# A change to a kernel

A Trainium2 kernel in raw Bass. Each change is traced through the code before it is run; then its result is given, and at the end why.

## The inputs

From the reference program:

~~~python
kernel_name = 'mk_gnn_preln_d4_gnn_r8_d6eeb2'
~~~

The reference program's inputs, by name, type and shape:

~~~text
x: float32 [1250, 512]
src: int32 [21250]
dst: int32 [21250]
edge_attr_128: float32 [21250, 128]
edge_weight: float32 [21250]
edge_weight1: float32 [21250, 1]
L0_gnn_W_self: float32 [512, 512]
L0_gnn_W_neigh: float32 [512, 512]
L0_gnn_bias: float32 [512]
L0_gnn_gamma: float32 [512]
L0_gnn_beta: float32 [512]
L1_gnn_W1: float32 [512, 256]
L1_gnn_b1: float32 [256]
L1_gnn_W2: float32 [256, 512]
L1_gnn_b2: float32 [512]
L2_gnn_W1: float32 [512, 640]
L2_gnn_b1: float32 [512]
L2_gnn_W2: float32 [512, 512]
L2_gnn_b2: float32 [512]
L2_gnn_W_ih: float32 [1536, 512]
L2_gnn_W_hh: float32 [1536, 512]
L2_gnn_b_ih: float32 [1536]
L2_gnn_b_hh: float32 [1536]
L2_gnn_gamma: float32 [512]
L2_gnn_beta: float32 [512]
L2_gnn_run_mean: float32 [512]
L2_gnn_run_var: float32 [512]
L3_gnn_W: float32 [512, 512]
L3_gnn_b: float32 [512]
~~~

## The kernel

This version passes the check below. Parts that the changes do not touch are left out, as marked.

~~~python
from contextlib import ExitStack
import numpy as np
import concourse.bass as bass
from concourse import mybir
F32 = mybir.dt.float32
I32 = mybir.dt.int32
F32R = mybir.dt.float32r
BF16 = mybir.dt.bfloat16
ALU = mybir.AluOpType
ACT = mybir.ActivationFunctionType
AX_X = mybir.AxisListType.X
P = 128
N = 1250
E = 21250
D = 512
DH = 256
DE = 128
NT = -(-N // P)
KT = D // P
# ... lines 20 to 24 left out
PAIR = 2 * P
CELLS = NT * NT
CELL_PAIRS = (E + CELLS * (PAIR - 1)) // PAIR
CELL_PAIRS = -(-CELL_PAIRS // 4) * 4
CELL_CHUNKS = 2 * CELL_PAIRS
DST_PAIRS = -(-((E + NT * (PAIR - 1)) // PAIR) // 4) * 4
DST_CHUNKS = 2 * DST_PAIRS
AW = CELLS * P
# ... lines 33 to 42 left out
def build_gnn(nc, x_in, src_in, dst_in, attr_in, w_in, w1_in, w_self, w_neigh, b0, gamma0, beta0,
              w1_1, b1_1, w2_1, b2_1, w1_2, b1_2, w2_2, b2_2, w_ih, w_hh, b_ih, b_hh,
# ... lines 45 to 50 left out
    wt_dram = {n: nc.dram_tensor("wt_" + n, (P, KT * D), F32, kind="Internal").ap() for n in wt_names}
    c_dram = [nc.dram_tensor(f"c{k}", (P, D), F32, kind="Internal").ap() for k in range(3)]
    h0_dram = nc.dram_tensor("h0", (P, NT * D), F32, kind="Internal").ap()
    ys_dram = nc.dram_tensor("ys", (P, NT * D), F32, kind="Internal").ap()
    adj3_dram = nc.dram_tensor("adj3", (P, AW), F32, kind="Internal").ap()
    w1e_dram = nc.dram_tensor("wt_w1e", (P, D), F32, kind="Internal").ap()
    with ExitStack() as ctx:
        def sb(name, shape, dt=F32):
            return ctx.enter_context(nc.sbuf_tensor(name, shape, dt))
        def sem(name):
            return ctx.enter_context(nc.semaphore(name))
# ... lines 62 to 68 left out
        h3 = parts3[:, 0:2 * NT * D].rearrange("p (a s f) -> p a s f", a=2, s=NT)
        a3 = parts3[:, 2 * NT * D:].rearrange("p (b a s d) -> p b a s d", b=2, a=2, s=NT)
        arena = sb("arena", [P, 2 * AW + 3 * NT * D])
        adj = arena[:, 0:2 * AW]
        matrices = arena[:, 0:3 * AW].rearrange("p (m f) -> p m f", m=3)
        nodes = arena[:, 2 * AW:].rearrange("p (a t d) -> p a t d", a=3, t=NT)
        xs = nodes[:, 0]
        h = nodes[:, 1]
        g = arena[:, 2 * AW + 2 * NT * D:]
        ws = sb("ws", [P, 2, KT, D])
# ... lines 79 to 88 left out
        ones = sb("ones", [P, 1])
# ... lines 90 to 94 left out
        deg = sb("deg", [P, 2 * NT])
# ... lines 96 to 99 left out
        places_at = sb("places_at", [1, CELL_PAIRS + DST_PAIRS], I32)
        cell_at = places_at[:, 0:CELL_PAIRS]
        dst_at = places_at[:, CELL_PAIRS:]
        gidx = sb("gidx", [P, GROUP], I32)
        cring = tiles[:, 3, 0:COL * 4].rearrange("p (c w) -> p c w", c=COL)
        pb = [ctx.enter_context(nc.psum_tensor(f"pb{n}", [P, 512], F32)) for n in range(8)]
        adj3 = adj.rearrange("p (m c d) -> p m c d", m=2, c=CELLS)
        wst = g[:, 0:2 * KT * 640].rearrange("p (b k f) -> p b k f", b=2, k=KT)
# ... lines 108 to 115 left out
        assert 2 * SW + B1 * THIRD <= 2 * AW and B2 * J <= B1 * THIRD
        xf = xs.rearrange("p t d -> p (t d)")
# ... lines 118 to 144 left out
        assert GROUP * P + GROUP // 2 * 3 * P <= arena.shape[1] - 3 * AW
        spare = arena[:, 3 * AW:]
# ... lines 147 to 149 left out
        deg_parts = spare[:, 0:2 * NT * P].rearrange("p (m t d) -> p m t d", m=2, t=NT)
        def ohd(k, n):
            return ohd_a[:, k:k + n] if k < 4 else ohd_b[:, k - 4:k - 4 + n]
        hf = h.rearrange("p t d -> p (t d)")
        w2_raw = hf[:, 0:KT * D].rearrange("p (k f) -> p k f", k=KT)
        m_out = hf[:, KT * D:2 * KT * D].rearrange("p (k f) -> p k f", k=KT)
        b2_wide = hf[:, 2 * KT * D:2 * KT * D + D].rearrange("p (k f) -> p k f", k=KT)
        c_out = hf[:, 2 * KT * D + D:2 * KT * D + 2 * D]
        b2_col = vec[:, 0, 0:KT]
        early = adj[:, 0:6 * D].rearrange("p (b f) -> p b f", b=6)
        he, ye = early[:, 0:4], early[:, 4:6]
        agg0 = g[:, 2048:2048 + 2 * D].rearrange("p (b f) -> p b f", b=2)
        aggT0 = g[:, 3072:3072 + 2 * D].rearrange("p (b k n) -> p b k n", b=2, k=KT)
        y0 = g[:, 4096:4096 + 2 * D].rearrange("p (b f) -> p b f", b=2)
        hT = tiles[:, 0:2].rearrange("p b (k n) -> p b k n", k=KT)
        g1 = g[:, 0:NT * DH].rearrange("p (t f) -> p t f", t=NT)
        x1 = g[:, NT * DH:2 * NT * DH].rearrange("p (t f) -> p t f", t=NT)
        a1 = tiles[:, 2, :].rearrange("p (b f) -> p b f", b=2)
        a1T = tiles[:, 3, :].rearrange("p (b k n) -> p b k n", b=2, k=2)
        y1 = tiles[:, 0:2]
        w1_sb = ws[:, 1].rearrange("p k f -> p (k f)")[:, 0:KT * DH].rearrange("p (k f) -> p k f", k=KT)
        w2_sb = ws[:, 1].rearrange("p k f -> p (k f)")[:, KT * DH:KT * DH + 2 * D].rearrange("p (k f) -> p k f", k=2)
        r2 = g.rearrange("p (t f) -> p t f", t=NT)
        gru_w = adj[:, 4 * (D + P):4 * (D + P) + 6 * KT * D].rearrange("p (b k f) -> p b k f", b=6, k=KT)
        acur = [4 * (D + P) + 6 * KT * D]
# ... lines 175 to 186 left out
        h2T = rows[:, 0:2].rearrange("p b (k n) -> p b k n", k=KT)
# ... lines 188 to 195 left out
        adj_part3 = adj[:, at3:at3 + 2 * NT * P].rearrange("p (b s d) -> p b s d", b=2, s=NT)
        b1_v, bx_v, by_v, bz_v, bw_v, cr_v, cz_v, cn_v = (vec2[:, k] for k in range(8))
        sc_v, sh_v = free[:, 0:D], free[:, D:2 * D]
# ... lines 199 to 216 left out
        for_act, act_read = sem("for_act"), sem("act_read")
        for_dve, dve_read = sem("for_dve"), sem("dve_read")
# ... lines 219 to 221 left out
        cells_loaded = sem("cells_loaded")
        e_loaded = [sem(f"e_loaded{k}") for k in range(2)]
        e_ready = sem("e_ready")
        e_scattered = [sem(f"e_scattered{k}") for k in range(COL)]
        x_free = sem("x_free")
# ... lines 227 to 233 stand in the diff
        b2_loaded, b2_ready = sem("b2_loaded"), sem("b2_ready")
        xe_loaded = [sem(f"xe_loaded{k}") for k in range(NT)]
        he_ready = sem("he_ready")
        he_stored = [sem(f"he_stored{k}") for k in range(4)]
        ye_stored = [sem(f"ye_stored{k}") for k in range(2)]
        h0_loaded = [sem(f"h0_loaded{k}") for k in range(2)]
        ys_loaded = [sem(f"ys_loaded{k}") for k in range(2)]
        y_used = sem("y_used")
        high3, low3 = sem("high3"), sem("low3")
        p_loaded, w3_loaded = sem("p_loaded"), sem("w3_loaded")
        h_ready = sem("h_ready")
        w_loaded = sem("w_loaded")
# ... lines 246 to 257 left out
        gate_in, gate_out = sem("gate_in"), sem("gate_out")
# ... lines 259 to 261 left out
                  ("neigh", 0), ("self", 0)]
        PREFIX2_AFTER = 8
        act_jobs = []
        for n, (name, third) in enumerate(blocks):
            act_jobs += [("w", n, k) for k in range(5 if n == 0 else KT)]
# ... lines 267 to 273 stand in the diff
        act_jobs += h1_jobs + [("a1T", t) for t in range(NT)]
        act_jobs += [("h2T", t) for t in range(NT)]
# ... lines 276 to 293 stand in the diff
        ROOT = numbered(root_jobs)
        A_LOW3 = [1] + [NT + 1 + t for t in range(1, NT)]
        wj = {b: A[("w", b, KT - 1 if b else 4)] + 1 for b in range(len(blocks))}
        raw_src = {"w1h": w1_2, "ih0": w_ih, "ih1": w_ih, "ih2": w_ih, "hh0": w_hh, "hh1": w_hh,
                   "hh2": w_hh, "w3": w_3, "self": w_self, "neigh": w_neigh}
        def act_bank(job):
            return pb[A[job] % 4]
        def dve_bank(job):
            return pb[4 + V[job] % 4]
# ... lines 303 to 305 left out
        def store_weights(sp, n):
            sp.wait_ge(act_read, wj[n])
            if n == 0:
                sp.dma_start(w1e_dram, tiles[:, 0]).then_inc(wt_stored[0], 16)
            sp.dma_start(wt_dram[blocks[n][0]], ws[:, n % 2].rearrange("p k f -> p (k f)")).then_inc(wt_stored[n % 2], 16)
        @block.sync
        def _(sp):
# ... lines 313 to 320 left out
            for k in range(KT):
# ... lines 322 to 326 left out
            part = zd // 6
            dz = dst_rows.rearrange("(p c) w -> p (c w)", p=P)
            for k in range(6):
                sp.dma_start(dz[:, k * part:(k + 1) * part], h.rearrange("p t d -> p (t d)")[:, 0:part]).then_inc(zeroed, 16)
            for n, (name, third) in enumerate(blocks):
                if n >= 2:
                    sp.wait_ge(for_act, wj[n - 2])
# ... lines 334 to 342 left out
                if blocks[n - 2][0][0:2] == "ih":
                    gate = blocks[n - 2][1]
                    sp.wait_ge(act_read, A[("c", gate)] + 1)
# ... lines 346 to 352 left out
            for t in range(NT):
                n = P if t + 1 < NT else LAST
                sp.dma_start(xs[0:n, t], x_in[t * P:t * P + n, :]).then_inc(xe_loaded[t], 16)
            for t in range(1, NT + 2):
                if t <= NT:
                    sp.wait_ge(he_ready, t)
                    sp.dma_start(h0_dram[:, (t - 1) * D:t * D], he[:, (t - 1) % 4]).then_inc(he_stored[(t - 1) % 4], 16)
                if t >= 2:
# ... lines 361 to 368 stand in the diff
                         cell_rows.rearrange("(p c) w -> p (c w)", p=P)[:, 0:CELL_CHUNKS * 4]).then_inc(cells_loaded, 16)
            edge_v = attr_in[0:JV * P, :].rearrange("(p j) f -> p j f", j=JV)
# ... lines 371 to 391 stand in the diff
                    sp.wait_ge(adj3_stored[0], 16)
                sp.dma_start(xs[:, t], x_in[t * P:(t + 1) * P, :]).then_inc(loaded, 16)
            sp.dma_start(xs[0:LAST, NT - 1], x_in[(NT - 1) * P:N, :]).then_inc(loaded, 16)
            turns = J // COL
            def edge_turn(i, last):
# ... lines 397 to 412 left out
            sp.wait_ge(for_dve, V[("y0", NT - 1)] + 1)
            sp.dma_start(ws[:, 0].rearrange("p k f -> p (k f)"), wt_dram["w1h"]).then_inc(p_loaded, 16)
            sp.wait_ge(h_ready, NT)
            sp.dma_start(vec[:, 0, 0:DH], b1_1.rearrange("(a f) -> a f", a=1).to_broadcast([P, DH])).then_inc(vec_loaded, 16)
            sp.dma_start(vec[:, 1], b2_1.rearrange("(a f) -> a f", a=1).to_broadcast([P, D])).then_inc(vec_loaded, 16)
            sp.wait_ge(for_dve, V[("a1", NT - 1)] + 1)
            sp.dma_start(b1_v, b1_2.rearrange("(a f) -> a f", a=1).to_broadcast([P, D])).then_inc(b1_loaded, 16)
            for v, row in ((bx_v, b_ih[0:D]), (by_v, b_ih[D:2 * D]), (bz_v, b_ih[2 * D:3 * D]),
                           (bw_v, b_hh[2 * D:3 * D]), (sc_v, gamma2), (sh_v, beta2)):
# ... lines 422 to 425 left out
            sp.wait_ge(h_ready, 2 * NT)
            sp.dma_start(vec[:, 0], b_hh[0:D].rearrange("(a f) -> a f", a=1).to_broadcast([P, D])).then_inc(vec2_loaded, 16)
            sp.dma_start(vec[:, 1], b_hh[D:2 * D].rearrange("(a f) -> a f", a=1).to_broadcast([P, D])).then_inc(vec2_loaded, 16)
            for t in range(NT):
                sp.wait_ge(dve_read, V[("p2", t)] + 1)
# ... lines 431 to 450 left out
            sp.dma_start(ws[:, 1].rearrange("p k f -> p (k f)"), wt_dram["w3"]).then_inc(w3_loaded, 16)
            sp.wait_ge(sums_added, DST_PAIRS)
            def load_adj3(t):
                sp.dma_start(adj_part3[:, t % 2], adj3_dram.rearrange("p (t s d) -> p t s d", t=NT, s=NT)[:, t]
                             ).then_inc(adj3_loaded[t % 2], 16)
            load_adj3(0)
            load_adj3(1)
            for t in range(2, NT):
                sp.wait_ge(low3, A_LOW3[t - 2])
                load_adj3(t)
            for t in range(NT):
                n = P if t + 1 < NT else LAST
                sp.wait_ge(x_done, t + 1)
                sp.dma_start(out[t * P:t * P + n, :], xs[0:n, t]).then_inc(stored, 16)
            sp.wait_ge(stored, 16 * NT)
        @block.gpsimd
        def _(pool):
# ... lines 468 to 488 left out
            nc.gpsimd.memset(ones[:], 1.0).then_inc(const_ready, 1)
            pool.wait_ge(zeroed, 16 * 7)
            pool.wait_ge(b2_loaded, 16 * KT)
            passed()
            nc.gpsimd.tensor_copy(b2_wide, b2_col.unsqueeze(2).to_broadcast([P, KT, P])).then_inc(b2_ready, 1)
            def cell_turn(i):
                for q in range(2):
                    c = slice(4 * q, 4 * q + 4)
# ... lines 497 to 506 left out
            for part in range(3):
                pool.wait_ge(order_ready[0], part + 1)
                first = part * (THIRD // COL)
                if part == 0:
                    cell_turn(0)
                    first = 1
                with pool.Fori(first, (part + 1) * (THIRD // COL)) as i:
                    cell_turn(i)
            pool.wait_ge(cells_loaded, 16)
            def weights_turn(i):
                for q in range(4):
# ... lines 518 to 520 left out
                    nc.gpsimd.tensor_tensor(hot[:, :, 1:3], hot[:, :, 0:1].to_broadcast([P, 2, 2, P]),
                                            cellm[:, bass.ds(GROUP * i + 2 * q, 2), 2:4].unsqueeze(3).to_broadcast([P, 2, 2, P]),
                                            ALU.mult).then_inc(weighted, 1)
# ... lines 524 to 529 left out
            def edge_turn(i, last):
                for q in range(2):
                    c = slice(4 * q, 4 * q + 4)
# ... lines 533 to 548 left out
            pool.wait_ge(h_ready, 2 * NT)
# ... lines 550 to 567 left out
        def _(act):
            def copy_job(job, dst, src=None):
                act.wait_ge(for_act, A[job] + 1)
                b = act_bank(job)
                nc.scalar.copy(dst, b[:, 0:src] if src else b[:]).then_inc(act_read, 1)
            for n in range(len(blocks)):
# ... lines 574 to 576 left out
                elif m >= 0:
                    act.wait_ge(for_act, A[("c", blocks[m][1])] + 1)
                for k in range(KT):
                    copy_job(("w", n, k), ws[:, n % 2, k])
                if n == 0:
                    copy_job(("w", 0, 4), tiles[:, 0])
                if blocks[n][0][0:2] == "ih":
# ... lines 584 to 586 left out
                    for k in range(KT):
                        copy_job(("m", gate, k), m_out[:, k])
                    copy_job(("c", gate), c_out)
            def flat(t4):
                return t4.rearrange("p k n -> p (k n)")
            def one_hot_sources():
                def turn(i):
                    for q in range(4):
                        at_least(act, block_done, 4 * i + q - 3)
                        for k in (2 * q, 2 * q + 1):
                            ins = nc.scalar.activation(ohs[:, k], iota1[:], ACT.Abs,
                                                       bias=cellm[:, bass.ds(GROUP * i + k, 1), 0:1].rearrange("p a w -> p (a w)"))
                        ins.then_inc(src_distance, 1)
# ... lines 600 to 605 left out
            def root(job, ap):
                act.wait_ge(square_ready, ROOT[job] + 1)
# ... lines 608 to 611 left out
            for t in range(NT):
                if t >= 2:
                    act.wait_ge(for_dve, V[("ys", t - 2)] + 1)
                copy_job(("hsT", t), flat(hT[:, t % 2]))
                if t + 2 < NT:
                    root(("he", t + 2), one_rstd[:])
            act.wait_ge(cells_loaded, 16)
            act.wait_ge(for_act, wj[len(blocks) - 1])
            one_hot_sources()
# ... lines 621 to 638 stand in the diff
                    root(("y0", NT - 1), one_rstd[:])
                if n == 9:
                    root(("h1", NT - 1), rstd[:, NT - 1:NT])
                if kind == "g1":
                    act.wait_ge(for_act, A[("g1", t)] + 1)
                    nc.scalar.activation(g1[:, t], act_bank(("g1", t))[:, 0:DH], ACT.Copy,
                                         scale=dinv[:, t:t + 1]).then_inc(act_read, 1)
                else:
# ... lines 647 to 656 stand in the diff
            act.wait_ge(for_dve, V[("a1", NT - 1)] + 1)
            for t in range(NT):
                if t >= 2:
                    act.wait_ge(for_dve, V[("p2", t - 2)] + 1)
                copy_job(("h2T", t), flat(h2T[:, t % 2]))
# ... lines 662 to 665 left out
            def turned_copy(c, k):
                act.wait_ge(turned, c + 1)
                at_least(act, edge_mm, c - 3)
                nc.scalar.copy(erowT[:, k % 4], pb[k % 2][:, 0:P]).then_inc(turned_read, 1)
# ... lines 670 to 693 left out
                turn(i, False)
            turn(DST_CHUNKS // GROUP - 1, True)
            root("bn", vec[:, 1])
            def copies(t):
                if t >= 2:
# ... lines 699 to 704 stand in the diff
                    copies(t + 1)
# ... lines 706 to 731 stand in the diff
                at_least(pe, act_read, A[job] - 3)
                return act_bank(job)
            def to_dve(job):
                at_least(pe, dve_read, V[job] - 3)
                return dve_bank(job)
            def turn_tile(job, tile):
                b = to_act(job)
                k = tile.shape[-1] // P
                for q in range(k):
                    ins = nc.tensor.transpose(b[:, q * P:(q + 1) * P], tile[:, q * P:(q + 1) * P], ident[:])
                ins.then_inc(for_act, 1)
            def sort_products(job, cols):
                b = to_dve(job)
                nc.tensor.matmul(b[:, 0:cols], tri, ptot[:, 0:cols], start=True, stop=True)
                nc.tensor.matmul(b[:, 128:128 + cols], onesq, ptot[:, 0:cols], start=True, stop=True).then_inc(for_dve, 1)
            def linear(job, parts, wide):
                b, done = (to_dve(job), for_dve) if job in V else (to_act(job), for_act)
                n = sum(x.shape[1] for x, _ in parts)
                m = 0
                for x, w in parts:
                    for k in range(x.shape[1]):
                        ins = nc.tensor.matmul(b[:, 0:wide], x[:, k], w[:, k], start=m == 0, stop=m == n - 1)
                        m += 1
                ins.then_inc(done, 1)
            def turn_weights(n):
                pe.wait_ge(raw_loaded[n % 2], 16 * (n // 2 + 1))
                for k in range(5 if n == 0 else KT):
                    b = to_act(("w", n, k))
                    f = (k * P) % 640
                    for o in range(KT):
                        ins = nc.tensor.transpose(b[:, o * P:(o + 1) * P], wst[:, n % 2, o, f:f + P], ident[:])
                    ins.then_inc(for_act, 1)
            pe.wait_ge(const_ready, 10)
            pe.wait_ge(totals_ready, 1)
            sort_products("prefix1", B1)
            for n in range(len(blocks)):
                turn_weights(n)
                if n == PREFIX2_AFTER:
                    pe.wait_ge(totals_ready, 2)
                    sort_products("prefix2", B2)
                if blocks[n][0][0:2] == "ih":
# ... lines 773 to 775 left out
                    pe.wait_ge(act_read, wj[n])
                    for k in range(KT + 1):
                        job = ("m", gate, k) if k < KT else ("c", gate)
                        b = to_act(job)
                        for o in range(KT):
                            left = w2_raw[:, o, k * P:(k + 1) * P] if k < KT else b2_wide[:, o]
                            ins = nc.tensor.matmul(b[:], left, ws[:, n % 2, o], start=o == 0, stop=o == KT - 1)
                        ins.then_inc(for_act, 1)
            pe.wait_ge(sorted_all, 1)
            b = to_dve("tables")
            nc.tensor.matmul(b[0:1, 0:P], tabf[:, 0:1], ident[:], start=True, stop=True)
            nc.tensor.matmul(b[0:1, P:2 * P], tabf[:, 1:2], ident[:], start=True, stop=True)
            nc.tensor.matmul(b[0:1, 2 * P:3 * P], tabf[:, 2:3], ident[:], start=True, stop=True).then_inc(for_dve, 1)
            def build_blocks():
                def turn(i):
                    for q in range(4):
                        n = 4 * i + q
                        at_least(pe, block_added, n - 3)
                        pe.wait_ge(src_hot, n + 1)
                        pe.wait_ge(weighted, n + 1)
                        for k in range(2):
                            ins = nc.tensor.matmul(pb[q][:, 0:3 * P], ohs[:, 2 * q + k],
                                                   ohd(2 * q + k, 1).rearrange("p a m d -> p (a m d)"), start=k == 0, stop=k == 1)
                        ins.then_inc(block_done, 1)
                turn(0)
                with pe.Fori(1, CELL_PAIRS // 4) as i:
                    turn(i)
            pe.wait_ge(he_ready, 1)
            turn_tile(("hsT", 0), he[:, 0])
            for t in range(NT):
                if t + 1 < NT:
                    pe.wait_ge(he_ready, t + 2)
                    turn_tile(("hsT", t + 1), he[:, (t + 1) % 4])
# ... lines 809 to 836 stand in the diff
            for t in range(NT):
                pe.wait_ge(h_ready, t + 1)
                turn_tile(("h1T", t), h[:, t])
                if t:
                    pe.wait_ge(act_read, A[("h1T", t - 1)] + 1)
                    linear(("g1", t - 1), [(hT[:, (t - 1) % 2], w1_sb)], DH)
            pe.wait_ge(act_read, A[("h1T", NT - 1)] + 1)
            linear(("g1", NT - 1), [(hT[:, (NT - 1) % 2], w1_sb)], DH)
            pe.wait_ge(act_read, A[("g1", NT - 1)] + 1)
            for t in range(NT):
# ... lines 847 to 857 stand in the diff
            for t in range(NT):
                pe.wait_ge(h_ready, NT + t + 1)
                turn_tile(("h2T", t), h[:, t])
                if t:
                    pe.wait_ge(act_read, A[("h2T", t - 1)] + 1)
                    linear(("p2", t - 1), [(h2T[:, (t - 1) % 2], ws[:, 0])], D)
            pe.wait_ge(act_read, A[("h2T", NT - 1)] + 1)
            linear(("p2", NT - 1), [(h2T[:, (NT - 1) % 2], ws[:, 0])], D)
            pe.wait_ge(w1e_loaded, 16)
            pe.wait_ge(dve_read, V[("p2", NT - 1)] + 1)
# ... lines 868 to 906 left out
            def blocks4(tile):
                return tile.rearrange("p (k n) -> p k n", k=KT)
# ... lines 909 to 912 left out
            for t in range(NT):
                if t + 1 < NT:
                    turns2(t + 1)
                pe.wait_ge(act_read, A[("hgT", t)] + 1)
# ... lines 917 to 922 left out
            def sum_neighbours3(t):
                b = to_dve(("agg3", t))
                pe.wait_ge(low3, A_LOW3[t])
                for k in range(NT):
                    if t == 0:
                        pe.wait_ge(low3, k + 2)
                    for left, right in ((0, 0), (0, 1), (1, 0)):
# ... lines 930 to 941 stand in the diff
        def _(dve):
            chain = [0]
            def link(ins):
                chain[0] += 1
                ins.then_inc(step, 1)
                dve.wait_ge(step, chain[0])
# ... lines 948 to 956 left out
            link(vstt(cell_f, dt_f, float(NT), st_f, ALU.mult, ALU.add))
# ... lines 958 to 960 left out
            link(vts(pay1[:, :, 0], st_f, 1.0, -1.0, ALU.add, ALU.mult))
# ... lines 962 to 967 left out
            link(vts(pay2[:, :, 1], dt_f, 1.0, -1.0, ALU.add, ALU.mult))
            def places(buckets, bucket_of, chunks, job, idx, tab_cols, width, ready):
# ... lines 970 to 977 left out
                vtt(ptot[:, 1:buckets], pcum[:, 1:buckets], pcum[:, 0:buckets - 1],
                    ALU.subtract).then_inc(totals_ready, 1)
                b = dve_bank(job)
                dve.wait_ge(for_dve, V[job] + 1)
# ... lines 982 to 987 left out
                link(vtt(offs[:, 0:buckets], endp[:, 0:buckets], nsup[:, 0:buckets], ALU.subtract))
                link(vts(offs[:, 0:buckets], offs[:, 0:buckets], float(PAIR), None, ALU.mult))
                link(nc.vector.memset(offs[:, buckets - 1:buckets], float(chunks * P)))
                link(vtt(offs[:, 0:buckets], offs[:, 0:buckets], b[:, 0:buckets], ALU.add))
                link(vtt(offs[:, 0:buckets], offs[:, 0:buckets], pcum[:, 0:buckets], ALU.subtract))
                link(vtt(offs[:, 0:buckets], offs[:, 0:buckets], ptot[:, 0:buckets], ALU.add))
                ins = vts(offs[:, 0:buckets], offs[:, 0:buckets], -1.0, None, ALU.add)
                ins.then_inc(dve_read, 1)
                dve.wait_ge(dve_read, V[job] + 1)
                for lo in range(0, J, width):
                    c = slice(lo, lo + width)
                    part = sel[:, 0:buckets * width].rearrange("p (b j) -> p b j", b=buckets)
                    for q in range(buckets):
                        ins = vstt(part[:, q], csb[:, q, c], offs[:, q:q + 1], ohb[:, q, c], ALU.add, ALU.mult)
                    link(ins)
                    link(nc.vector.tensor_reduce(sum_a[:, c], part.rearrange("p b j -> p j b"), AX_X, ALU.add))
# ... lines 1004 to 1008 left out
                    link(vstt(sum_a[:, c], sum_a[:, c], float(chunks + SPARE), sum_b[:, c], ALU.mult, ALU.add))
# ... lines 1010 to 1013 left out
            places(B1, cell_b, CELL_CHUNKS, "prefix1", idx1, [0, 1], THIRD, order_ready[0])
            link(vts(tabf[:, 0:2], tabf[:, 0:2], float(CELLS - 1), float(P), ALU.min, ALU.mult))
            places(B2, dt_b, DST_CHUNKS, "prefix2", idx2, [2], J, order_ready[1])
            vts(tabf[:, 2:3], tabf[:, 2:3], float(NT - 1), float(D), ALU.min, ALU.mult).then_inc(sorted_all, 1)
            nc.vector.memset(xs[:, NT - 1], 0.0).then_inc(x_free, 1)
            nc.vector.memset(adj[:, 6 * D:], 0.0)
            b = dve_bank("tables")
            dve.wait_ge(for_dve, V["tables"] + 1)
            link(nc.vector.tensor_copy(cell_at, b[0:1, 0:CELL_PAIRS]))
            nc.vector.tensor_copy(dst_at, b[0:1, 2 * P:2 * P + DST_PAIRS]).then_inc(dve_read, 1)
            dve.wait_ge(dve_read, V["tables"] + 1)
            def inverse_root(job, ap, square):
                square.then_inc(square_ready, 1)
                dve.wait_ge(root_ready, ROOT[job] + 1)
                link(nc.vector.reciprocal(ap, ap))
            def layernorm(job, dst, src):
                link(nc.vector.bn_stats(stats[:], src))
                link(nc.vector.bn_aggr(one_mv[:], stats[:]))
                inverse_root(job, one_rstd[:], vts(one_rstd[:], one_mv[:, 1:2], LN_EPS, None, ALU.add))
                link(vts(dst, src, one_mv[:, 0:1], one_rstd[:], ALU.subtract, ALU.mult))
            def relu_norm(job, first, end):
                inverse_root(job, rstd[:, first:end], vts(rstd[:, first:end], mv[:, first:end, 1], LN_EPS, None, ALU.add))
                for t in range(first, end):
                    link(vts(h[:, t], xs[:, t], mv[:, t, 0:1], rstd[:, t:t + 1], ALU.subtract, ALU.mult))
                    vts(h[:, t], h[:, t], 0.0, None, ALU.max).then_inc(h_ready, 1)
            def read(job, emit):
                dve.wait_ge(for_dve, V[job] + 1)
                emit(dve_bank(job)).then_inc(dve_read, 1)
                dve.wait_ge(dve_read, V[job] + 1)
            dve.wait_ge(vec_loaded, 48)
            def norm0(t):
                if t >= 4:
                    dve.wait_ge(he_stored[t % 4], 16 * (t // 4))
                    dve.wait_ge(for_act, A[("hsT", t - 4)] + 1)
                dve.wait_ge(xe_loaded[t], 16)
                layernorm(("he", t), he[:, t % 4], xs[:, t])
# ... lines 1050 to 1052 left out
            for t in range(NT):
# ... lines 1054 to 1057 left out
                read(("ys", t), lambda b: vtt(ye[:, t % 2], b[:], vec[:, 0], ALU.add))
            dve.wait_ge(for_act, A[("hsT", NT - 1)] + 1)
            dve.wait_ge(m_stored, 16 * 6)
            for k in range(4):
                dve.wait_ge(he_stored[k], 16 * ((NT + 3 - k) // 4))
# ... lines 1063 to 1065 left out
            link(nc.vector.memset(arena[:, 2 * AW:3 * AW], 0.0))
# ... lines 1067 to 1071 left out
            def add_block(i, q):
# ... lines 1073 to 1075 left out
                at_least(dve, block_added, n)
                cell = matrices[:, :, bass.ds(at, P)]
                vtt(cell, pb[q][:, 0:3 * P].rearrange("p (m d) -> p m d", m=3), cell, ALU.add).then_inc(block_added, 1)
# ... lines 1079 to 1085 left out
            turns = CELL_PAIRS // 4
# ... lines 1087 to 1091 left out
            turn(turns - 1, True)
            dve.wait_ge(block_added, CELL_PAIRS)
            for m in range(2):
                for t in range(NT):
                    ins = nc.vector.tensor_reduce(deg_parts[:, m, t], adj3[:, m, t * NT:(t + 1) * NT].rearrange("p s d -> p d s"),
                                                  AX_X, ALU.add)
# ... lines 1098 to 1120 stand in the diff
                read(("y0", t), lambda b: vtt(y, b[:], y, ALU.add))
                layernorm(("y0", t), y, y)
                link(vtt(y, y, vec[:, 1], ALU.mult))
                link(vtt(y, y, vec[:, 2], ALU.add))
                if t == 0:
                    dve.wait_ge(loaded, 16 * NT)
                chain[0] += 1
                vtt(xs[:, t], xs[:, t], y, ALU.add).then_inc(step, 1)
                dve.wait_ge(step, chain[0])
                dve.sem_inc(y_used, 1)
                link(nc.vector.bn_stats(stats[:], xs[:, t]))
# ... lines 1132 to 1134 left out
            for t in range(NT):
                x = x1[:, t]
                read(("x1", t), lambda b: vtt(x, b[:, 0:DH], g1[:, t], ALU.add))
                link(vstt(x, x, dinv[:, t:t + 1], vec[:, 0, 0:DH], ALU.mult, ALU.add))
                vts(x, x, 0.0, dinv[:, t:t + 1], ALU.max, ALU.mult).then_inc(x1_ready, 1)
            dve.wait_ge(x1_ready, NT)
            def sum1(t):
                if t >= 2:
# ... lines 1143 to 1151 stand in the diff
                inverse_root(("n1", t), one_rstd[:], vts(one_rstd[:], one_rstd[:], 1e-24, None, ALU.max))
                link(vstt(xs[:, t], y, one_rstd[:], xs[:, t], ALU.mult, ALU.add))
                layernorm(("h2", t), h[:, t], xs[:, t])
                vts(h[:, t], h[:, t], 0.0, None, ALU.max).then_inc(h_ready, 1)
            dve.wait_ge(b1_loaded, 16)
            for t in range(NT):
                if t >= 2:
                    dve.wait_ge(p_stored[t % 2], 16 * (t // 2))
                read(("p2", t), lambda b: vtt(tiles[:, 2 + t % 2], b[:], b1_v, ALU.add))
# ... lines 1161 to 1168 left out
            def low(i, k):
                dve.wait_ge(high_ready, GROUP * i + k + 1)
                vstt(low_part[:, k % 4], rows[:, k], 0.0, high[:, k % 4].bitcast(F32), ALU.max, ALU.subtract).then_inc(msg_ready, 1)
# ... lines 1172 to 1193 left out
            turn(turns - 1, False, True)
            add_sums(turns - 1, 3)
            dve.wait_ge(vec2_loaded, 16 * 13)
            inverse_root("bn", vec[:, 1], vts(vec[:, 1], vec[:, 1], BN_EPS, None, ALU.add))
            link(vtt(sc_v, sc_v, vec[:, 1], ALU.mult))
# ... lines 1199 to 1204 stand in the diff
                for gate, name, c_v, b_v in ((r, "r", cr_v, bx_v), (z, "z", cz_v, by_v)):
                    read((name, t), lambda b: vstt(gate, c_v, count, b[:], ALU.mult, ALU.add))
                    vtt(gate, gate, b_v, ALU.add).then_inc(gate_in, 1)
# ... lines 1208 to 1224 stand in the diff
            def sum3(t):
# ... lines 1226 to 1245 stand in the diff
        "L0_gnn_bias", "L0_gnn_gamma", "L0_gnn_beta", "L1_gnn_W1", "L1_gnn_b1", "L1_gnn_W2", "L1_gnn_b2",
        "L2_gnn_W1", "L2_gnn_b1", "L2_gnn_W2", "L2_gnn_b2", "L2_gnn_W_ih", "L2_gnn_W_hh", "L2_gnn_b_ih",
        "L2_gnn_b_hh", "L2_gnn_gamma", "L2_gnn_beta", "L2_gnn_run_mean", "L2_gnn_run_var", "L3_gnn_W", "L3_gnn_b"]
def kernel(**inputs):
    import numpy as _np
    import concourse.bacc as _bacc
# ... lines 1252 to 1263 left out
~~~

## The check

Each version is built for the chip and then run in the instruction-level simulator with its race detector on. The run must end, and the outputs must be finite and agree with the reference within bounds. A version can fail by a data race, a semaphore race, a deadlock, NaN or inf, wrong values, a read of memory that it has not written, or a refusal by the build. The simulator fills memory that was never written with NaN and refuses most reads of bytes that still belong to an earlier tile. The race detector takes semaphore waits and drains, with what follows from them, as order. Queue order serves between TensorE's matmuls and transposes, except in the row-tile case below; on another engine it does not order a compute instruction's write after an earlier compute instruction's read, whatever the distance. It also counts as data races, when nothing orders them, two engines on one PSUM bank and 32-partition quadrant, reads included; two matmuls from different row tiles of one tiling mode into one bank and quadrant; and two Pool instructions in which different Q7 cores both read or both write the same 16 partitions, the cores being counted from each operand's start partition. A wait on an engine's compute instruction covers its earlier compute instructions. Most reads of SBUF or PSUM bytes last written under another tensor's name are refused, padding included.

## Change 1, to the kernel above

~~~diff
--- before.py
+++ after.py
@@ -227,7 +227,7 @@
         src_distance, src_hot = sem("src_distance"), sem("src_hot")
         dst_hot, weighted = sem("dst_hot"), sem("weighted")
         block_done, block_added = sem("block_done"), sem("block_added")
-        adj3_stored = [sem(f"adj3_stored{k}") for k in range(3)]
+        adj3_stored = [sem(f"adj3_stored{k}") for k in range(4)]
         adj3_loaded = [sem(f"adj3_loaded{k}") for k in range(2)]
         deg_ready = sem("deg_ready")
         w2_loaded, m_stored = sem("w2_loaded"), sem("m_stored")
@@ -267,7 +267,7 @@
             if name[0:2] == "ih":
                 act_jobs += [("m", third, k) for k in range(KT)] + [("c", third)]
         act_jobs += [("hsT", t) for t in range(NT)]
-        act_jobs += [("agg0T", t) for t in range(NT)]
+        act_jobs += ["deg"] + [("agg0T", t) for t in range(NT)]
         h1_jobs = [("h1T", 0)]
         for t in range(NT):
             h1_jobs += ([("h1T", t + 1)] if t + 1 < NT else []) + [("g1", t)]
@@ -276,18 +276,18 @@
         act_jobs += [(kind, t) for t in range(NT) for kind in ("r2T", "hgT")]
         act_jobs += [("agg3T", t) for t in range(NT)]
         A = numbered(act_jobs)
-        dve_jobs = ["prefix1", "prefix2", "tables"] + [("ys", t) for t in range(NT)] + ["deg", ("agg0", 0)]
-        for t in range(NT):
-            dve_jobs += ([("agg0", t + 1)] if t + 1 < NT else []) + [("y0", t)]
-        dve_jobs += [("x1", t) for t in range(NT)] + [("a1", 0)]
-        for t in range(NT):
-            dve_jobs += ([("a1", t + 1)] if t + 1 < NT else []) + [("y1", t)]
+        dve_jobs = ["prefix1", "prefix2", "tables"] + [("ys", t) for t in range(NT)]
+        def sums_then(a, y):
+            order = [(a, 0), (a, 1)]
+            for t in range(NT):
+                order += ([(a, t + 2)] if t + 2 < NT else []) + [(y, t)]
+            return order
+        dve_jobs += sums_then("agg0", "y0")
+        dve_jobs += [("x1", t) for t in range(NT)] + sums_then("a1", "y1")
         dve_jobs += [("p2", t) for t in range(NT)]
         for t in range(NT):
             dve_jobs += [("r", t), ("z", t), ("hn", t), ("in", t)]
-        dve_jobs += [("agg3", 0)]
-        for t in range(NT):
-            dve_jobs += ([("agg3", t + 1)] if t + 1 < NT else []) + [("y3", t)]
+        dve_jobs += sums_then("agg3", "y3")
         V = numbered(dve_jobs)
         root_jobs = [("he", t) for t in range(NT)] + ["dinv"] + [("y0", t) for t in range(NT - 1)] + ["h1", ("y0", NT - 1), ("h1", NT - 1)]
         root_jobs += [(kind, t) for t in range(NT) for kind in ("n1", "h2")] + ["bn"] + [("h3", t) for t in range(NT)]
@@ -361,8 +361,9 @@
                     sp.wait_ge(dve_read, V[("ys", t - 2)] + 1)
                     sp.dma_start(ys_dram[:, (t - 2) * D:(t - 1) * D], ye[:, t % 2]).then_inc(ye_stored[t % 2], 16)
             sp.wait_ge(for_dve, V[("ys", NT - 1)] + 1)
-            sp.dma_start(w1_sb, w1_1.rearrange("(k p) f -> p k f", p=P)).then_inc(w_loaded, 16)
-            sp.dma_start(w2_sb, w2_1.rearrange("(k p) f -> p k f", p=P)).then_inc(w_loaded, 16)
+            for k in range(4):
+                sp.wait_ge(he_stored[k], 16 * ((NT + 3 - k) // 4))
+            sp.dma_start(ws[:, 1].rearrange("p k f -> p (k f)"), h0_dram[:, 0:KT * D]).then_inc(h0_loaded[0], 16)
             for k in range(COL):
                 sp.wait_ge(c_scattered[k], 16 * (J // COL))
             sp.dma_start(cellm[:].rearrange("p c w -> p (c w)"),
@@ -371,21 +372,18 @@
             for q in range(2):
                 sp.dma_start(ering[:, 4 * q:4 * q + 4, 0:DE], edge_v[:, 4 * q:4 * q + 4, :]).then_inc(e_loaded[q], 16)
             sp.wait_ge(block_added, CELL_PAIRS)
-            edges3 = [0, NT * D, 2 * NT * D, AW]
+            edges3 = [0, NT * D, (NT + KT) * D, 2 * NT * D, AW]
             def store3(k):
                 part3 = slice(edges3[k], edges3[k + 1])
                 sp.dma_start(adj3_dram[:, part3], matrices[:, 2, part3]).then_inc(adj3_stored[k], 16)
+            store3(2)
+            sp.wait_ge(adj3_stored[2], 16)
+            sp.dma_start(hf[:, KT * D:], h0_dram[:, KT * D:]).then_inc(h0_loaded[1], 16)
+            store3(3)
             store3(1)
-            for k in range(4):
-                sp.wait_ge(he_stored[k], 16 * ((NT + 3 - k) // 4))
+            store3(0)
             for k in range(2):
                 sp.wait_ge(ye_stored[k], 16 * (NT // 2))
-            sp.wait_ge(adj3_stored[1], 16)
-            for k in range(2):
-                part = slice(k * NT * D // 2, (k + 1) * NT * D // 2)
-                sp.dma_start(hf[:, part], h0_dram[:, part]).then_inc(h0_loaded[k], 16)
-            store3(2)
-            store3(0)
             sp.wait_ge(x_free, 2)
             for t in range(NT - 1):
                 if t == 0:
@@ -621,18 +619,25 @@
             root("dinv", dinv[:])
             def load_ys(t):
                 nc.scalar.dma_start(y0[:, t % 2], ys_dram[:, t * D:(t + 1) * D]).then_inc(ys_loaded[t % 2], 16)
-            act.wait_ge(dve_read, V["deg"] + 1)
+            copy_job("deg", deg[:], 2 * NT)
             load_ys(0)
             load_ys(1)
-            for t in range(NT):
+            def turned0(t):
                 if t >= 2:
                     act.wait_ge(for_dve, V[("y0", t - 2)] + 1)
                 copy_job(("agg0T", t), flat(aggT0[:, t % 2]))
+            turned0(0)
+            for t in range(NT):
+                if t + 1 < NT:
+                    turned0(t + 1)
                 if t < NT - 1:
                     root(("y0", t), one_rstd[:])
                 if 1 <= t < NT - 1:
                     act.wait_ge(y_used, t)
                     load_ys(t + 1)
+            act.wait_ge(for_dve, V[("agg0", NT - 1)] + 1)
+            nc.scalar.dma_start(w1_sb, w1_1.rearrange("(k p) f -> p k f", p=P)).then_inc(w_loaded, 16)
+            nc.scalar.dma_start(w2_sb, w2_1.rearrange("(k p) f -> p k f", p=P)).then_inc(w_loaded, 16)
             root("h1", rstd[:, 0:NT - 1])
             for n, (kind, t) in enumerate(h1_jobs):
                 if n == 5:
@@ -647,10 +652,14 @@
                     if t >= 2:
                         act.wait_ge(for_act, A[("g1", t - 2)] + 1)
                     copy_job(("h1T", t), flat(hT[:, t % 2]))
-            for t in range(NT):
+            def turned1(t):
                 if t >= 2:
                     act.wait_ge(for_dve, V[("y1", t - 2)] + 1)
                 copy_job(("a1T", t), flat(a1T[:, t % 2]), DH)
+            turned1(0)
+            for t in range(NT):
+                if t + 1 < NT:
+                    turned1(t + 1)
                 if t < NT - 1:
                     root(("n1", t), one_rstd[:])
                     root(("h2", t), one_rstd[:])
@@ -699,6 +708,14 @@
                     act.wait_ge(for_dve, V[("in", t - 2)] + 1)
                 copy_job(("r2T", t), r2T[t % 2])
                 copy_job(("hgT", t), hgT[t % 2])
+            def high_matrix(t):
+                act.wait_ge(adj3_loaded[t % 2], 16 * (t // 2 + 1))
+                if t >= 2:
+                    act.wait_ge(for_dve, V[("agg3", t - 2)] + 1)
+                nc.scalar.copy(a3[:, t % 2, 0], adj_part3[:, t % 2]).then_inc(high3, 1)
+            def high_rows(k):
+                act.wait_ge(h_ready, 2 * NT + k + 1)
+                nc.scalar.copy(h3[:, 0, k], h[:, k]).then_inc(high3, 1)
             copies(0)
             for t in range(NT):
                 if t + 1 < NT:
@@ -706,26 +723,28 @@
                 for k in range(2):
                     act.wait_ge(gate_in, 3 * t + k + 1)
                     nc.scalar.activation(gates[:, k], gates[:, k], ACT.Sigmoid).then_inc(gate_out, 1)
+                if t == NT - 1:
+                    act.wait_ge(for_dve, V[("in", t)] + 1)
+                    high_matrix(0)
                 act.wait_ge(gate_in, 3 * t + 3)
                 nc.scalar.activation(gates[:, 2], gates[:, 2], ACT.Tanh).then_inc(gate_out, 1)
+                if t == NT - 1:
+                    for k in range(KT):
+                        high_rows(k)
                 root(("h3", t), one_rstd[:])
-            def high_matrix(t):
-                act.wait_ge(adj3_loaded[t % 2], 16 * (t // 2 + 1))
-                if t >= 2:
-                    act.wait_ge(for_dve, V[("agg3", t - 2)] + 1)
-                nc.scalar.copy(a3[:, t % 2, 0], adj_part3[:, t % 2]).then_inc(high3, 1)
-            act.wait_ge(for_dve, V[("in", NT - 1)] + 1)
-            act.wait_ge(h_ready, 3 * NT)
-            high_matrix(0)
-            for k in range(NT):
-                nc.scalar.copy(h3[:, 0, k], h[:, k]).then_inc(high3, 1)
+            for k in range(KT, NT):
+                high_rows(k)
             high_matrix(1)
-            for t in range(NT):
-                if t + 2 < NT:
-                    high_matrix(t + 2)
+            high_matrix(2)
+            def turned3(t):
                 if t >= 2:
                     act.wait_ge(for_dve, V[("y3", t - 2)] + 1)
                 copy_job(("agg3T", t), flat(hT[:, t % 2]))
+            turned3(0)
+            for t in range(NT - 1):
+                if t + 3 < NT:
+                    high_matrix(t + 3)
+                turned3(t + 1)
         @block.tensor
         def _(pe):
             def to_act(job):
@@ -809,28 +828,44 @@
                 pe.wait_ge(act_read, A[("hsT", t)] + 1)
                 linear(("ys", t), [(hT[:, t % 2], ws[:, 1])], D)
             build_blocks()
-            pe.wait_ge(deg_ready, 1)
-            b = to_dve("deg")
-            for m in range(2):
-                for t in range(NT):
-                    ins = nc.tensor.matmul(b[:, m * NT + t:m * NT + t + 1], deg_parts[:, m, t], ones[:], start=True, stop=True)
-            ins.then_inc(for_dve, 1)
             def matrix(m, t):
                 return adj3[:, m, t * NT:(t + 1) * NT]
             def sum_neighbours(job, blocks_of, rows_of, wide):
                 b = to_dve(job)
                 for s in range(NT):
-                    if job == ("agg0", 0) and s % (NT // 2) == 0:
-                        pe.wait_ge(h0_loaded[s // (NT // 2)], 16)
                     ins = nc.tensor.matmul(b[:, 0:wide], blocks_of[:, s], rows_of[:, s, 0:wide],
                                            start=s == 0, stop=s == NT - 1)
                 ins.then_inc(for_dve, 1)
-            sum_neighbours(("agg0", 0), matrix(0, 0), h, D)
-            for t in range(NT):
-                if t + 1 < NT:
-                    sum_neighbours(("agg0", t + 1), matrix(0, t + 1), h, D)
+            def sum0(t, tiles_of):
+                b = to_dve(("agg0", t))
+                for s in tiles_of:
+                    ins = nc.tensor.matmul(b[:], matrix(0, t)[:, s], ws[:, 1, s] if s < KT else h[:, s],
+                                           start=s == 0, stop=s == NT - 1)
+                if tiles_of[-1] == NT - 1:
+                    ins.then_inc(for_dve, 1)
+            pe.wait_ge(block_added, CELL_PAIRS)
+            pe.wait_ge(h0_loaded[0], 16)
+            for t in range(3):
+                sum0(t, range(KT))
+            pe.wait_ge(h0_loaded[1], 16)
+            sum0(0, range(KT, NT))
+            sum0(1, range(KT, NT))
+            pe.wait_ge(deg_ready, 1)
+            b = to_act("deg")
+            for m in range(2):
+                for t in range(NT):
+                    ins = nc.tensor.matmul(b[:, m * NT + t:m * NT + t + 1], deg_parts[:, m, t], ones[:], start=True, stop=True)
+            ins.then_inc(for_act, 1)
+            def turn0(t):
                 pe.wait_ge(dve_read, V[("agg0", t)] + 1)
                 turn_tile(("agg0T", t), agg0[:, t % 2])
+            for t in range(NT):
+                if t + 2 < NT:
+                    sum0(t + 2, range(KT, NT) if t == 0 else range(NT))
+                if t == 0:
+                    turn0(0)
+                if t + 1 < NT:
+                    turn0(t + 1)
                 pe.wait_ge(act_read, A[("agg0T", t)] + 1)
                 linear(("y0", t), [(aggT0[:, t % 2], ws[:, 0])], D)
             pe.wait_ge(w_loaded, 32)
@@ -847,11 +882,16 @@
                 sum_neighbours(("x1", t), matrix(1, t), g1, DH)
             pe.wait_ge(x1_ready, NT)
             sum_neighbours(("a1", 0), matrix(1, 0), x1, DH)
-            for t in range(NT):
-                if t + 1 < NT:
-                    sum_neighbours(("a1", t + 1), matrix(1, t + 1), x1, DH)
+            sum_neighbours(("a1", 1), matrix(1, 1), x1, DH)
+            def turn1(t):
                 pe.wait_ge(dve_read, V[("a1", t)] + 1)
                 turn_tile(("a1T", t), a1[:, t % 2])
+            turn1(0)
+            for t in range(NT):
+                if t + 2 < NT:
+                    sum_neighbours(("a1", t + 2), matrix(1, t + 2), x1, DH)
+                if t + 1 < NT:
+                    turn1(t + 1)
                 pe.wait_ge(act_read, A[("a1T", t)] + 1)
                 linear(("y1", t), [(a1T[:, t % 2], w2_sb)], D)
             pe.wait_ge(p_loaded, 16)
@@ -930,12 +970,17 @@
                         ins = nc.tensor.matmul(b[:], a3[:, t % 2, left, k], h3[:, right, k], start=k == 0 and left + right == 0,
                                                stop=k == NT - 1 and left == 1)
                 ins.then_inc(for_dve, 1)
-            sum_neighbours3(0)
-            for t in range(NT):
-                if t + 1 < NT:
-                    sum_neighbours3(t + 1)
+            def turn3(t):
                 pe.wait_ge(dve_read, V[("agg3", t)] + 1)
                 turn_tile(("agg3T", t), tiles[:, 2 + t % 2])
+            sum_neighbours3(0)
+            sum_neighbours3(1)
+            turn3(0)
+            for t in range(NT):
+                if t + 2 < NT:
+                    sum_neighbours3(t + 2)
+                if t + 1 < NT:
+                    turn3(t + 1)
                 pe.wait_ge(act_read, A[("agg3T", t)] + 1)
                 linear(("y3", t), [(hT[:, t % 2], ws[:, 1])], D)
         @block.vector
@@ -1098,23 +1143,25 @@
             ins.then_inc(deg_ready, 1)
             dve.wait_ge(adj3_stored[0], 16)
             nc.vector.memset(xs[:, NT - 1], 0.0).then_inc(x_free, 1)
-            read("deg", lambda b: nc.vector.tensor_copy(deg[:], b[:, 0:2 * NT]))
+            dve.wait_ge(act_read, A["deg"] + 1)
             link(vts(invc[:], deg[:, 0:NT], 1.0, None, ALU.max))
             link(nc.vector.reciprocal(invc[:], invc[:]))
             link(vts(dmask[:], deg[:, NT:2 * NT], 1.0, None, ALU.add))
             inverse_root("dinv", dinv[:], vts(dinv[:], dmask[:], 2.0 ** -116, None, ALU.max))
             link(vts(dmask[:], dmask[:], 0.0, None, ALU.is_gt))
             link(vtt(dinv[:], dinv[:], dmask[:], ALU.mult))
-            dve.wait_ge(adj3_stored[2], 16)
+            dve.wait_ge(adj3_stored[3], 16)
             def mean0(t):
                 if t >= 2:
                     dve.wait_ge(for_act, A[("agg0T", t - 2)] + 1)
                 read(("agg0", t), lambda b: vts(agg0[:, t % 2], b[:], invc[:, t:t + 1], None, ALU.mult))
             mean0(0)
-            for t in range(NT):
-                if t + 1 < NT:
-                    mean0(t + 1)
-                else:
+            mean0(1)
+            for t in range(NT):
+                if t + 2 < NT:
+                    mean0(t + 2)
+                if t == NT - 1:
+                    dve.wait_ge(adj3_stored[1], 16)
                     relu_norm("h1", 0, NT - 1)
                 y = y0[:, t % 2]
                 dve.wait_ge(ys_loaded[t % 2], 16 * (t // 2 + 1))
@@ -1143,9 +1190,10 @@
                     dve.wait_ge(for_act, A[("a1T", t - 2)] + 1)
                 read(("a1", t), lambda b: vtt(a1[:, t % 2], b[:, 0:DH], x1[:, t], ALU.add))
             sum1(0)
-            for t in range(NT):
-                if t + 1 < NT:
-                    sum1(t + 1)
+            sum1(1)
+            for t in range(NT):
+                if t + 2 < NT:
+                    sum1(t + 2)
                 y = y1[:, t % 2]
                 read(("y1", t), lambda b: vstt(y, b[:], dinv[:, t:t + 1], vec[:, 1], ALU.mult, ALU.add))
                 link(nc.vector.tensor_tensor_reduce(h[:, t], y, y, 1.0, 0.0, ALU.mult, ALU.add, one_rstd[:]))
@@ -1199,6 +1247,12 @@
             link(vtt(vec[:, 0], vec[:, 0], sc_v, ALU.mult))
             link(vtt(sh_v, sh_v, vec[:, 0], ALU.subtract))
             dve.wait_ge(sums_added, DST_PAIRS)
+            def low_matrix(t):
+                dve.wait_ge(high3, A_LOW3[t])
+                vtt(a3[:, t % 2, 1], adj_part3[:, t % 2], a3[:, t % 2, 0].bitcast(F32), ALU.subtract).then_inc(low3, 1)
+            def low_rows(k):
+                dve.wait_ge(high3, k + 2)
+                vtt(h3[:, 1, k], h[:, k], h3[:, 0, k].bitcast(F32), ALU.subtract).then_inc(low3, 1)
             for t in range(NT):
                 r, z, n, m = (gates[:, k] for k in range(4))
                 count = deg[:, t:t + 1]
@@ -1208,17 +1262,25 @@
                 read(("hn", t), lambda b: vtt(n, b[:], bw_v, ALU.add))
                 dve.wait_ge(gate_out, 3 * t + 1)
                 link(vtt(n, n, r, ALU.mult))
+                dve.wait_ge(gate_out, 3 * t + 2)
+                link(vtt(z, z, sc_v, ALU.mult))
+                factor, rest = r, xs[:, t]
+                link(vtt(factor, sc_v, z, ALU.subtract))
+                link(vtt(z, z, h[:, t], ALU.mult))
+                link(vtt(z, z, h[:, t], ALU.add))
+                link(vtt(z, z, sh_v, ALU.add))
+                link(vtt(rest, rest, z, ALU.add))
                 read(("in", t), lambda b: vstt(m, cn_v, count, b[:], ALU.mult, ALU.add))
                 link(vtt(m, m, bz_v, ALU.add))
                 vtt(n, n, m, ALU.add).then_inc(gate_in, 1)
-                link(vtt(xs[:, t], xs[:, t], h[:, t], ALU.add))
+                if t == NT - 1:
+                    low_matrix(0)
                 dve.wait_ge(gate_out, 3 * t + 3)
-                link(vtt(m, h[:, t], n, ALU.subtract))
-                link(vtt(m, m, z, ALU.mult))
-                link(vtt(m, m, n, ALU.add))
-                link(vtt(m, m, sc_v, ALU.mult))
-                link(vtt(m, m, sh_v, ALU.add))
-                link(vtt(xs[:, t], xs[:, t], m, ALU.add))
+                link(vtt(n, n, factor, ALU.mult))
+                link(vtt(xs[:, t], xs[:, t], n, ALU.add))
+                if t == NT - 1:
+                    for k in range(KT):
+                        low_rows(k)
                 layernorm(("h3", t), h[:, t], xs[:, t])
                 vts(h[:, t], h[:, t], 0.0, None, ALU.max).then_inc(h_ready, 1)
             dve.wait_ge(vec_loaded, 96)
@@ -1226,20 +1288,17 @@
                 if t >= 2:
                     dve.wait_ge(for_act, A[("agg3T", t - 2)] + 1)
                 read(("agg3", t), lambda b: nc.vector.tensor_copy(tiles[:, 2 + t % 2], b[:]))
-            def low_matrix(t):
-                dve.wait_ge(high3, A_LOW3[t])
-                vtt(a3[:, t % 2, 1], adj_part3[:, t % 2], a3[:, t % 2, 0].bitcast(F32), ALU.subtract).then_inc(low3, 1)
-            low_matrix(0)
-            for k in range(NT):
-                dve.wait_ge(high3, k + 2)
-                vtt(h3[:, 1, k], h[:, k], h3[:, 0, k].bitcast(F32), ALU.subtract).then_inc(low3, 1)
+            for k in range(KT, NT):
+                low_rows(k)
             low_matrix(1)
             sum3(0)
-            for t in range(NT):
+            low_matrix(2)
+            sum3(1)
+            for t in range(NT):
+                if t + 3 < NT:
+                    low_matrix(t + 3)
                 if t + 2 < NT:
-                    low_matrix(t + 2)
-                if t + 1 < NT:
-                    sum3(t + 1)
+                    sum3(t + 2)
                 read(("y3", t), lambda b: vtt(xs[:, t], b[:], xs[:, t], ALU.add))
                 vtt(xs[:, t], xs[:, t], vec[:, 2], ALU.add).then_inc(x_done, 1)
 _INS = ["x", "src", "dst", "edge_attr_128", "edge_weight", "edge_weight1", "L0_gnn_W_self", "L0_gnn_W_neigh",
~~~

### Trace

1. The hunks, in the diff's order.
- `adj3_stored` goes from 3 to 4 semaphores.
- "deg" moves from the DVE job list to `act_jobs`, between hsT and agg0T, so its bank moves from pb4–7 to pb0–3.
- `sums_then` renumbers the agg0/y0, a1/y1 and agg3/y3 jobs with sums two ahead.
- SP: the w1/w2 loads leave; h0 tiles 0–3 go to `ws[:, 1]`, tiles 4–9 to `hf[:, KT * D:]`; `edges3` has four parts.
- ACT: `copy_job("deg", ...)` replaces a wait on dve_read; `turned0`, `turned1`, `turned3` run one ahead; w1/w2 load on the ACT queue; `high_matrix(0)` and rows 0–3 move into the gate loop.
- PE: `sum0` splits the agg0 sums, deg goes through `to_act`, and turns run ahead for agg0, a1 and agg3.
- DVE: it waits on act_read for deg; `mean0`, `sum1`, `sum3` run two ahead; gate algebra is reordered; low parts move.

2. Numbers. NT = 10, KT = 4, D = 512, AW = 12800, CELL_PAIRS = 184. `matrices[:, 2]` is arena 25600–38400: xs (5120), h (5120), then 2560 of g. `edges3` is [0, 5120, 7168, 10240, 12800], so the parts are xs, h tiles 0–3, h tiles 4–9 and the head of g.

3. Does the h0 load into `ws[:, 1]` meet a live reader? SP first waits `for_dve, V[("ys", NT - 1)] + 1`, which covers the ys matmuls that read `ws[:, 1]`. It also waits `he_stored[k], 16 * ((NT + 3 - k) // 4)`, that is 48, 48, 32, 32. Those match stores of t = 0,4,8; 1,5,9; 2,6; 3,7, so the DRAM data has landed. The old w1_sb and w2_sb covered the same 2048 columns at this point. Closed by these two waits.

4. Does `hf[:, KT * D:]` overwrite unsaved cell sums? It is columns 2048–5120 of h, which is part 2. `store3(2)` follows `sp.wait_ge(block_added, CELL_PAIRS)`, and `sp.wait_ge(adj3_stored[2], 16)` precedes the load. Closed.

5. PE sums. V[("agg0",0)] is 3 + 10 = 13, so agg0 0, 1, 2 use pb5, pb6, pb7: three open groups in three banks. Tile 2 stops at s = 3 with no increment and resumes at t = 0 with `range(KT, NT)`, start false, in the same bank. The increments come in order 0, 1, 2, then y0(0), as `sums_then` numbers them. PE waits for block_added, `h0_loaded[0]` and `h0_loaded[1]` before the reads. Closed.

6. Deg on PE: `to_act("deg")` needs act_read ≥ A["deg"] - 3. With hsT all copied, act_read equals A["deg"], so it passes. Its bank is one of pb0–3, which build_blocks used; `pe.wait_ge(block_added, CELL_PAIRS)` means that DVE has read those. The matmuls then raise for_act to A["deg"] + 1. PE is not held up here.

7. Deg on ACT and DVE. Does ACT reach `copy_job("deg", ...)`? The ACT stream after the hsT loop is `one_hot_sources()`, then the context line `root("dinv", dinv[:])`, then the definition of `load_ys`, then `copy_job("deg", deg[:], 2 * NT)`. So the root call stands before the copy.
- `root` begins with `act.wait_ge(square_ready, ROOT[job] + 1)`. ROOT["dinv"] is 10, after ten "he" roots, so the wait is for square_ready ≥ 11.
- The printed increment is in `inverse_root`: `square.then_inc(square_ready, 1)`. The ten `layernorm(("he", t), ...)` calls give 10. The eleventh is `inverse_root("dinv", dinv[:], vts(dinv[:], dmask[:], ...))` on DVE.

8. Does DVE get to that eleventh increment? Its stream is the deg_parts reductions with deg_ready, `dve.wait_ge(adj3_stored[0], 16)`, the xs memset, then `dve.wait_ge(act_read, A["deg"] + 1)`, then invc, dmask and `inverse_root("dinv", ...)`. The wait on act_read stands before the increment. act_read holds A["deg"] after the last hsT copy. The increment to A["deg"] + 1 is `nc.scalar.copy(...).then_inc(act_read, 1)` inside `copy_job("deg", ...)`, behind ACT's root wait.
So ACT waits for square_ready = 11 from DVE, and DVE waits for act_read from ACT. Before the change, DVE copied deg itself with `read("deg", ...)`, which needed only PE's for_dve, so the root could come first.

9. Could another increment break the cycle? An extra square_ready would disagree with the ROOT numbering, in which each job has one count. act_read is numbered one per ACT job, and "deg" is the next one. The architecture page of the Trainium skill says each engine has its own instruction stream and engines synchronise only through semaphores, so the copy has no route past the root wait. The other users are downstream: PE issues deg and stops in `turn0(0)`, which waits on dve_read from `mean0(0)`, and SP cannot finish. Lines 608–611 are left out, but they follow the wait in `root`.

10. Is there a race before that point? `store3(3)`, `store3(1)`, `store3(0)` only read matrices. The xs memset and the xs loads wait for `adj3_stored[0]`; `x_free` reaches 2 through that memset. Deg_parts lies at arena 38400 and above, beyond part 3. No earlier conflict shows.

11. Remaining places, briefly. w1/w2 on ACT wait `for_dve, V[("agg0", NT - 1)] + 1`, so the last sum's reads of `ws[:, 1]` are over; PE waits `w_loaded, 32`. DVE waits `adj3_stored[3]` before agg0 (g 2048–3072) and `adj3_stored[1]` before `relu_norm` writes h. These close.

12. The last layer. high3 counts matrix 0 as 1, rows 0–9 as 2–11, matrix 1 as 12; low3 follows the same order, and A_LOW3 is [1, 12, 13, ...]. ACT's `high_rows(k)` for k < 4 needs h_ready 2*NT + k + 1, already met at t = 9. Low_matrix(2) on DVE needs high_matrix(2), which waits for agg3 0; low3 for that is already issued. No second cycle shows.
The gate algebra also holds: `z` becomes z·sc, `factor` is sc − z·sc, `rest` gains z·sc·h + h + sh, and n·factor is added. This equals xs + h + sc·(n + z(h − n)) + sh. r is overwritten only after `vtt(n, n, r, ALU.mult)`.

13. Weighing. One fault stands, and it holds on every schedule: ACT's dinv root precedes the deg copy that DVE needs before it can feed that root. It is met right after the block building, before any output is written. The forecast is a hang.

Verdict before the run: it deadlocks (chance of passing: 3 in 100).

### Result

The version deadlocked.

~~~text
DeadlockException: Deadlock detected!
simulate(): machine quiescent with 15 timeline(s) still parked — deadlock:
  Core 0: DVE waits for ACT, ACT waits for DVE.
  The program has branches, so an instruction said to be still to come may never run.
  Core 0: DVE is stuck at I-5556 (TensorScalarPtr, kernel.py:1147): act_read (Sem121) is 66 and must be >= 67. ACT I-1396 (TensorCopy, kernel.py:570) would add 1,
~~~

## Trying a fix

Steps 7 and 8 of the trace found this fault: `act_read` at 66 against 67 is `A["deg"]` against `A["deg"] + 1`, while ACT is parked in `root("dinv", dinv[:])`. The repair must put `copy_job("deg", ...)` ahead of that root.

~~~diff
--- before.py
+++ after.py
@@ -617,8 +617,8 @@
             act.wait_ge(for_act, wj[len(blocks) - 1])
             one_hot_sources()
+            copy_job("deg", deg[:], 2 * NT)
             root("dinv", dinv[:])
             def load_ys(t):
                 nc.scalar.dma_start(y0[:, t % 2], ys_dram[:, t * D:(t + 1) * D]).then_inc(ys_loaded[t % 2], 16)
-            copy_job("deg", deg[:], 2 * NT)
             load_ys(0)
             load_ys(1)
~~~

ACT's copy now needs only `for_act` from PE's deg matmuls, which need `deg_ready` and no dinv root. DVE then sees `act_read` at 67 and feeds the root. Job and root numbers stay, and `load_ys` still follows the matmuls that read `deg_parts`, over which `y0` lies. The run now reaches the two-ahead sums and the moved last-layer copies; `parts3` is declared in left-out lines, so an overlap there is the main risk. A pass is likely. Chance of passing: 82 in 100.

The patched version passed the check.

The run confirms the order: with the copy first, nothing parks and the outputs agree; the patched version was not run on a chip. The patch cures the fault and gives up nothing of the change, because the dinv root needs `deg` in any case. The overlap feared for `parts3` rested on left-out lines, and the run found no fault there. The other hunks passed together, none tested alone.

## Why change 1 failed

The rule that decides the case comes from the code together with the Trainium skill's architecture page: each engine runs its own instruction stream, and engines meet only through semaphores. ACT's wait on `square_ready` in the dinv root and DVE's wait on `act_read` would hang a chip as well (not run).

The trace in hindsight. Steps 7 and 8 decided it, and they hold. The patched version settles the doubts of steps 3 to 6 and 10 to 12 for the simulator: h0 in `ws[:, 1]`, the open agg0 groups, the adj3 stores, the low3 order and the gate algebra all stand in it unchanged. The order of the waits did not rest on left-out lines, since `root`'s first wait is printed. The calls of `norm0` behind the count of ten are left out; that count rests on the ten "he" jobs in `root_jobs`. The trace named no second fault, and the run showed none.

To carry over. When a job moves to another engine's in-order stream, check that no wait ahead of its new place needs an increment which comes, directly or through other engines, only after the job's result.
